# A change to a kernel

A Trainium2 kernel in Tile for eight cores. Each change is traced through the code before it is run; then its result is given, and at the end why.

## The inputs

From the reference program:

~~~python
kernel_name = 'mk_seq_preln_d1_jaxref_r8_17adc1'
~~~

The reference program's inputs, by name, type and shape, before any split over the cores:

~~~text
L0_attn_x: bfloat16 [2, 2048, 128]
L0_attn_w_q: bfloat16 [128, 128]
L0_attn_w_k: bfloat16 [128, 128]
L0_attn_w_v: bfloat16 [128, 128]
L0_attn_g_q: bfloat16 [8]
L0_attn_g_k: bfloat16 [8]
L0_attn_w_o: bfloat16 [128, 128]
L0_attn_b_o: bfloat16 [128]
L0_attn_gamma: bfloat16 [128]
L0_attn_beta: bfloat16 [128]
L0_ffn_switch_w: bfloat16 [128, 8]
L0_ffn_switch_b: bfloat16 [8]
L0_ffn_w1: bfloat16 [8, 128, 512]
L0_ffn_b1: bfloat16 [8, 512]
L0_ffn_w2: bfloat16 [8, 512, 128]
L0_ffn_b2: bfloat16 [8, 128]
~~~

## The kernel

This version passes the check below. Lines that stand in the diff are not repeated here, as marked.

~~~python
# ... lines 1 to 3 stand in the diff
from concourse import mybir
F32 = mybir.dt.float32
F16 = mybir.dt.float16
BF16 = mybir.dt.bfloat16
I32 = mybir.dt.int32
U32 = mybir.dt.uint32
# ... lines 10 to 23 stand in the diff
    return ap.unsqueeze(axis).to_broadcast(shape)
def kernel(tc, ins, outs):
    nc = tc.nc
# ... lines 27 to 47 stand in the diff
        wp = st.enter_context(tc.sbuf_pool(name="work", bufs=2))
        psS = st.enter_context(tc.psum_pool(name="psS", bufs=2))
# ... lines 50 to 81 stand in the diff
        SY.dma_start(out=bo[:], in_=ins["L0_attn_b_o"].rearrange("(o d) -> o d", o=1))
        sw = cp.tile([P, 8], BF16, name="sw")
        SY.dma_start(out=sw[:], in_=ins["L0_ffn_switch_w"][:, :])
        sb = cp.tile([1, 8], BF16, name="sb")
        SY.dma_start(out=sb[:], in_=ins["L0_ffn_switch_b"].rearrange("(o d) -> o d", o=1))
        b1 = cp.tile([8, 512], BF16, name="b1")
        SY.dma_start(out=b1[:], in_=ins["L0_ffn_b1"][:, :])
        b2 = cp.tile([8, P], BF16, name="b2")
        SY.dma_start(out=b2[:], in_=ins["L0_ffn_b2"][:, :])
        w1 = cp.tile([P, 8, 512], BF16, name="w1")
        w2 = cp.tile([P, 4, 8, P], BF16, name="w2")
        for e in range(8):
            SY.dma_start(out=w1[:, e], in_=ins["L0_ffn_w1"][e])
# ... lines 95 to 392 stand in the diff
~~~

## The check

Each version is built for the chip and then run in the instruction-level simulator with its race detector on. The run must end, and the outputs must be finite and agree with the reference within bounds. A version can fail by a data race, a semaphore race, a deadlock, NaN or inf, wrong values, a read of memory that it has not written, or a refusal by the build. The simulator fills memory that was never written with NaN and refuses most reads of bytes that still belong to an earlier tile. Tile gives a tile its slot at its first write; tiles of one tag take their slots in the order in which the code first writes them, while other ready work may be reordered; a deadlock over slots is found when the kernel is built.

## Change 1, to the kernel above

~~~diff
--- before.py
+++ after.py
@@ -1,3 +1,4 @@
+import contextlib
 import numpy as np
 import concourse.bass as bass
 import concourse.tile as tile
@@ -10,14 +11,12 @@
 ALU = mybir.AluOpType
 AF = mybir.ActivationFunctionType
 AX = mybir.AxisListType
+ET = mybir.EngineType
 N_CORES = 8
 P = 128
 EPS = 1e-5
 NT = 16
-GT = 2
-NG = 2
-GQ = GT * P
-VP = 4 * P + 8
+GROUPS = ((0, 2), (2, 1), (3, 1))
 def input_shard_spec():
     return {"L0_attn_x": ("core_a", None, None)}
 def bc(ap, axis, shape):
@@ -27,21 +26,18 @@
     x_d = ins["L0_attn_x"]
     out_d = outs[0]
     V, S, G, T, SY = nc.vector, nc.scalar, nc.gpsimd, nc.tensor, nc.sync
-    S.preload_act_table_set("gelu_apprx_tanh_and_others")
-    ident_np = np.eye(P, dtype=np.float16)
     hmask = np.kron(np.eye(16, dtype=np.float32), np.ones((8, 8), np.float32))
     hsel = np.kron(np.eye(16, dtype=np.float32), np.ones((8, 1), np.float32))
     mmask = np.zeros((P, 4), np.float32)
     for p in range(P):
         mmask[p, (p // 8) % 4] = 1.0
     iota8 = np.tile(np.arange(8, dtype=np.float32)[None, :], (P, 1))
-    cf = nc.inline_tensor(np.concatenate([hmask, hsel, mmask, iota8], 1).astype(np.float32))
-    ci = nc.inline_tensor(ident_np)
+    cf = nc.inline_tensor(np.concatenate([np.eye(P), hmask, hsel, mmask, iota8], 1).astype(np.float32))
+    ci = nc.inline_tensor(np.eye(P, dtype=np.float16))
     selnp = np.zeros((8, 8 * P), np.float16)
     for e in range(8):
         selnp[e, e * P:(e + 1) * P] = 1.0
     cs = nc.inline_tensor(selnp)
-    import contextlib
     st = contextlib.ExitStack()
     with st:
         cp = st.enter_context(tc.sbuf_pool(name="const", bufs=1))
@@ -50,32 +46,32 @@
         psO = st.enter_context(tc.psum_pool(name="psO", bufs=1))
         psM = st.enter_context(tc.psum_pool(name="psM", bufs=1))
         pid = SY.partition_id()
-        xt = []
+        xo = cp.tile([P, 4, P], BF16, name="xo")
+        xk = [xo]
+        for j in range(1, 4):
+            xk.append(cp.tile([P, 4, P], BF16, name=f"xk{j}"))
         for j in range(4):
-            t = cp.tile([P, 4, P], BF16, name=f"xt{j}")
             off = SY.snap(((pid + j) & 3) * 512, min_val=0, max_val=1536)
-            SY.dma_start(out=t[:], in_=x_d[0, bass.ds(off, 512), :].rearrange("(p t) d -> p t d", t=4))
-            xt.append(t)
+            src = x_d[0, bass.ds(off, 512), :].rearrange("(p t) d -> p t d", t=4)
+            SY.dma_start(out=xk[j][:], in_=src)
         ident = cp.tile([P, P], F16, name="ident")
         S.dma_start(out=ident[:], in_=ci[:, :])
-        cft = cp.tile([P, 156], F32, name="cft")
+        wqk = cp.tile([P, 3, P], BF16, name="wqk")
+        S.dma_start(out=wqk[:, 0], in_=ins["L0_attn_w_q"][:, :])
+        G.dma_start(out=wqk[:, 1], in_=ins["L0_attn_w_k"][:, :])
+        cft = cp.tile([P, 284], F32, name="cft")
         S.dma_start(out=cft[:], in_=cf[:, :])
-        hm_t, hs_t, mm_t, io_t = cft[:, 0:128], cft[:, 128:144], cft[:, 144:148], cft[:, 148:156]
+        id32, hm_t, hs_t = cft[:, 0:128], cft[:, 128:256], cft[:, 256:272]
+        mm_t, io_t = cft[:, 272:276], cft[:, 276:284]
         gb = cp.tile([P, 4], BF16, name="gb")
-        S.dma_start(out=gb[:, 0:1], in_=ins["L0_attn_gamma"].rearrange("(p o) -> p o", o=1))
-        S.dma_start(out=gb[:, 1:2], in_=ins["L0_attn_beta"].rearrange("(p o) -> p o", o=1))
-        wk = cp.tile([P, P], BF16, name="wk")
-        wq = cp.tile([P, P], BF16, name="wq")
-        wv = cp.tile([P, P], BF16, name="wv")
+        G.dma_start(out=gb[:, 0:1], in_=ins["L0_attn_gamma"].rearrange("(p o) -> p o", o=1))
+        G.dma_start(out=gb[:, 1:2], in_=ins["L0_attn_beta"].rearrange("(p o) -> p o", o=1))
+        for c, nm in ((2, "L0_attn_g_q"), (3, "L0_attn_g_k")):
+            G.dma_start(out=gb[:, c:c + 1], in_=ins[nm].rearrange("(a d) -> a d", a=1).to_broadcast([16, 8]))
+        G.dma_start(out=wqk[:, 2], in_=ins["L0_attn_w_v"][:, :])
         wo = cp.tile([P, P], BF16, name="wo")
-        G.dma_start(out=wk[:], in_=ins["L0_attn_w_k"][:, :])
-        G.dma_start(out=wq[:], in_=ins["L0_attn_w_q"][:, :])
-        G.dma_start(out=wv[:], in_=ins["L0_attn_w_v"][:, :])
-        for c, nm in ((2, "L0_attn_g_q"), (3, "L0_attn_g_k")):
-            for h in range(16):
-                pass
-            G.dma_start(out=gb[:, c:c + 1], in_=ins[nm].rearrange("(a d) -> a d", a=1).to_broadcast([16, 8]))
         G.dma_start(out=wo[:], in_=ins["L0_attn_w_o"][:, :])
+        wq, wk, wv = wqk[:, 0], wqk[:, 1], wqk[:, 2]
         sel = cp.tile([8, 8, P], F16, name="sel")
         SY.dma_start(out=sel[:].rearrange("a b c -> a (b c)"), in_=cs[:, :])
         bo = cp.tile([1, P], BF16, name="bo")
@@ -95,298 +91,427 @@
         for e in range(8):
             SY.dma_start(out=w2[:, :, e], in_=ins["L0_ffn_w2"][e].rearrange("(c p) d -> p c d", p=P))
         gbf = cp.tile([P, 4], F32, name="gbf")
-        V.tensor_copy(gbf[:], gb[:])
         ones = cp.tile([1, P], BF16, name="ones")
-        V.memset(ones[:], 1.0)
-        bdq = cp.tile([P, P], BF16, name="bdq")
-        V.tensor_scalar(bdq[:], hm_t, gbf[:, 2:3], None, op0=ALU.mult)
-        bdk = cp.tile([P, 16], BF16, name="bdk")
-        V.tensor_scalar(bdk[:], hs_t, gbf[:, 3:4], None, op0=ALU.mult)
+        bdq = cp.tile([P, P], F16, name="bdq")
+        bdk = cp.tile([P, 16], F16, name="bdk")
+        hmb = cp.tile([P, P], BF16, name="hmb")
         KT = cp.tile([P, NT, P], F16, name="KT")
         Qm = cp.tile([P, 4, 512], F16, name="Qm")
         gq = cp.tile([P, 512], F32, name="gq")
-        Vp = [cp.tile([P, 4, P], F16, name=f"Vp{k}") for k in range(NT)]
-        for k in range(NT):
-            G.memset(Vp[k][:].rearrange("a b c -> a (b c)"), 0.0)
+        Vp = [cp.tile([P, 4 * 136], F16, name=f"Vp{k}") for k in range(NT)]
         NTB = 4
-        Tb = [cp.tile([P, 6, 258], F16, name=f"Tb{k}") for k in range(NTB)]
-        for t in Tb:
-            G.memset(t[:, :, 256:258], 1.0)
-        def rsqrt(out, src, shape, tag, iters=2):
-            y = wp.tile(shape, F32, name=f"rs_y{tag}")
-            a = wp.tile(shape, F32, name=f"rs_a{tag}")
-            V.tensor_scalar(y[:].bitcast(I32), src.bitcast(I32), -0.5, float(0x5F3759DF), op0=ALU.mult, op1=ALU.add)
+        Tb = [cp.tile([P, 1548], F16, name=f"Tb{k}") for k in range(2 * NTB)]
+        mv = cp.tile([P, NT, 2], F32, name="mv")
+        rs = cp.tile([P, 2, NT], F32, name="rs")
+        vr = cp.tile([P, NT], F32, name="vr")
+        every = [cp.tile([P, 8, n * P], BF16, name=f"every{g}") for g, (_, n) in enumerate(GROUPS)]
+        k_done, v_done, q_done = set(), set(), set()
+        def newton(out, src, shape, tag, iters=2):
+            w = src.shape[-1] if len(shape) == 2 else None
+            y = wp.tile(shape, F32, name=f"rs_y{tag}")[:]
+            a = wp.tile(shape, F32, name=f"rs_a{tag}")[:]
+            if w is not None:
+                y, a = y[:, 0:w], a[:, 0:w]
+            V.tensor_scalar(y.bitcast(I32), src.bitcast(I32), -0.5, float(0x5F3759DF), op0=ALU.mult, op1=ALU.add)
             for it in range(iters):
-                dst = out if it == iters - 1 else y[:]
-                V.tensor_tensor(a[:], y[:], y[:], op=ALU.mult)
-                V.scalar_tensor_tensor(a[:], a[:], -0.5, src, op0=ALU.mult, op1=ALU.mult)
-                V.scalar_tensor_tensor(dst, a[:], 1.5, y[:], op0=ALU.add, op1=ALU.mult)
-        def prologue(j):
-            first = j == 0
-            x = xt[j]
-            bst = wp.tile([P, 4, 6], F32, name="bst")
-            mv = wp.tile([P, 4, 2], F32, name="mv")
-            for t in range(4):
-                V.bn_stats(bst[:, t], x[:, t])
-                V.bn_aggr(mv[:, t], bst[:, t])
-            yield
-            ab = wp.tile([P, 2, 4], F32, name="ab")
-            V.tensor_scalar(ab[:, 0], mv[:, :, 1], 1.0 + EPS, EPS * EPS, op0=ALU.mult, op1=ALU.add)
-            V.tensor_scalar(ab[:, 1], mv[:, :, 1], EPS, None, op0=ALU.add)
-            rs = wp.tile([P, 2, 4], F32, name="rs")
-            rsqrt(rs[:], ab[:], [P, 2, 4], "a")
-            yield
+                dst = out if it == iters - 1 else y
+                V.tensor_tensor(a, y, y, op=ALU.mult)
+                V.scalar_tensor_tensor(a, a, -0.5, src, op0=ALU.mult, op1=ALU.mult)
+                V.scalar_tensor_tensor(dst, a, 1.5, y, op0=ALU.add, op1=ALU.mult)
+        def sqrt_recip(out, src, shape, tag):
+            y = wp.tile(shape, F32, name=f"sq_y{tag}")
+            S.activation(y[:], src, AF.Sqrt)
+            V.reciprocal(out, y[:])
+        def xtile(k):
+            return xk[k // 4][:, k % 4]
+        def stats(k0, n, use_act):
+            bst = wp.tile([P, n, 6], F32, name=f"bst{n}")
+            for t in range(n):
+                V.bn_stats(bst[:, t], xtile(k0 + t))
+                V.bn_aggr(mv[:, k0 + t], bst[:, t])
+            ab = wp.tile([P, 2, n], F32, name=f"ab{n}")
+            V.tensor_scalar(ab[:, 0], mv[:, k0:k0 + n, 1], 1.0 + EPS, EPS * EPS, op0=ALU.mult, op1=ALU.add)
+            V.tensor_scalar(ab[:, 1], mv[:, k0:k0 + n, 1], EPS, None, op0=ALU.add)
+            if use_act:
+                sqrt_recip(rs[:, :, k0:k0 + n], ab[:], [P, 2, n], f"s{n}")
+            else:
+                newton(rs[:, :, k0:k0 + n], ab[:], [P, 2, n], f"s{n}")
+            return ab
+        def vscale(k0, n, ab):
+            V.tensor_tensor(vr[:, k0:k0 + n], ab[:, 0], rs[:, 0, k0:k0 + n], op=ALU.mult)
+            V.tensor_tensor(vr[:, k0:k0 + n], vr[:, k0:k0 + n], rs[:, 1, k0:k0 + n], op=ALU.mult)
+        def chunk(k0, n, qn, first, psum, xnT=None):
+            W = n * P
             xs = wp.tile([P, 4, P], F16, name="xs")
-            for t in range(4):
-                V.tensor_scalar(xs[:, t], x[:, t], mv[:, t, 0:1], rs[:, 0, t:t + 1], op0=ALU.subtract, op1=ALU.mult)
-            vr = wp.tile([P, 4], F32, name="vr")
-            V.tensor_tensor(vr[:], ab[:, 0], rs[:, 0], op=ALU.mult)
-            V.tensor_tensor(vr[:], vr[:], rs[:, 1], op=ALU.mult)
-            yield
+            for t in range(n):
+                k = k0 + t
+                V.tensor_scalar(xs[:, t], xtile(k), mv[:, k, 0:1], rs[:, 0, k:k + 1], op0=ALU.subtract, op1=ALU.mult)
+            yield
+            pT = psum().bitcast(F16)[:, 0:W]
+            for t in range(n):
+                T.transpose(pT[:, t * P:(t + 1) * P], xs[:, t], ident[:])
+            if xnT is None:
+                xnT = wp.tile([P, 512], F16, name="xnT")
+            xsT = wp.tile([P, 512], F16, name="xsT")
+            V.tensor_scalar(xnT[:, 0:W], pT, gbf[:, 0:1], gbf[:, 1:2], op0=ALU.mult, op1=ALU.add)
+            if not first:
+                V.tensor_copy(xsT[:, 0:W], pT)
+            yield
+            projs = [("q", wq), ("k", wk)] if qn else [("k", wk)]
+            pk = {}
+            if len(projs) * W <= 512:
+                bank = psum()
+                for c, (nm, w) in enumerate(projs):
+                    pk[nm] = bank[:, c * W:(c + 1) * W]
+                whole = bank[:, 0:len(projs) * W]
+            assert len(projs) * W <= 512
+            LW = len(projs) * W
+            for nm, w in projs:
+                T.matmul(pk[nm], lhsT=w, rhs=xnT[:, 0:W], start=True, stop=True)
+            sq = wp.tile([P, 512], BF16, name="sq")
+            kc = wp.tile([P, 512], F32, name="kc")
             if first:
-                big1 = psS.tile([P, 3, 512], F32, name="S")
-                big2 = psS.tile([P, 3, 512], F32, name="S")
-                slots = [big1[:, 0], big1[:, 1], big1[:, 2], big2[:, 0], big2[:, 1], big2[:, 2]]
-                def ps():
-                    return slots.pop(0)
+                S.activation(sq[:, 0:LW], whole, AF.Square)
+                V.tensor_copy(kc[:, 0:LW], whole)
+                S.copy(xsT[:, 0:W], pT)
             else:
-                def ps():
-                    m = psM.tile([P, 512], F32, name="M")
-                    return m[:]
-            pT = ps().bitcast(F16)[:, 0:512]
-            for t in range(4):
-                T.transpose(pT[:, t * P:(t + 1) * P], xs[:, t], ident[:])
-            xnT = wp.tile([P, 512], F16, name="xnT")
-            xsT = wp.tile([P, 512], F16, name="xsT")
-            V.tensor_scalar(xnT[:], pT, gbf[:, 0:1], gbf[:, 1:2], op0=ALU.mult, op1=ALU.add)
-            (S.copy if first else V.tensor_copy)(xsT[:], pT)
-            yield
-            def norm(w, tag):
-                pk = ps()
-                for t in range(4):
-                    T.matmul(pk[:, t * P:(t + 1) * P], lhsT=xnT[:, t * P:(t + 1) * P], rhs=w[:], start=True, stop=True)
-                sq = wp.tile([P, 512], F32, name=f"sq{tag}")
-                S.activation(sq[:], pk, AF.Square)
-                ss = wp.tile([P, 64], F32, name=f"ss{tag}")
-                V.tensor_reduce(ss[:], sq[:].rearrange("p (a d) -> p a d", d=8), axis=AX.X, op=ALU.add)
-                V.tensor_scalar(ss[:], ss[:], 1e-24, None, op0=ALU.max)
-                rn = wp.tile([P, 64], F32, name=f"rn{tag}")
-                rsqrt(rn[:], ss[:], [P, 64], "n" + tag)
-                kh = wp.tile([P, 4, P], F16, name=f"kh{tag}")
+                V.tensor_copy(kc[:, 0:LW], whole)
+                V.tensor_tensor(sq[:, 0:LW], whole, kc[:, 0:LW], op=ALU.mult)
+            yield
+            pss = psum()[:, 0:LW]
+            T.matmul(pss, lhsT=hmb[:], rhs=sq[:, 0:LW], start=True, stop=True)
+            rn = wp.tile([P, 512], F32, name="rn")
+            nrm = wp.tile([P, 512], F16, name="nrm")
+            if first:
+                rt = wp.tile([P, 512], F32, name="rt")
+                S.activation(rt[:, 0:LW], pss, AF.Sqrt)
+                S.preload_act_table_set("gelu_apprx_tanh_and_others")
+                V.reciprocal(rn[:, 0:LW], rt[:, 0:LW])
+            else:
+                ss = wp.tile([P, 512], F32, name="ss")
+                V.tensor_scalar(ss[:, 0:LW], pss, 1e-24, None, op0=ALU.max)
+                newton(rn[:, 0:LW], ss[:, 0:LW], [P, 512], "n")
+            kn = KT[:, k0:k0 + n].rearrange("p a b -> p (a b)")
+            off = LW - W
+            V.scalar_tensor_tensor(kn, rn[:, off:LW], 1e12, kc[:, off:LW], op0=ALU.min, op1=ALU.mult)
+            k_done.update(range(k0, k0 + n))
+            if qn:
+                q_done.add(k0)
+                V.scalar_tensor_tensor(nrm[:, 0:W], rn[:, 0:W], 1e12, kc[:, 0:W], op0=ALU.min, op1=ALU.mult)
+                for m in range(4):
+                    V.tensor_scalar(Qm[:, m, k0 * P:(k0 + qn) * P], nrm[:, 0:W], mm_t[:, m:m + 1], None, op0=ALU.mult)
+            yield
+            if not first:
+                for _ in range(3):
+                    yield
+            pz = psum()
+            for t in range(n):
+                T.matmul(pz[:, t * 16:(t + 1) * 16], lhsT=KT[:, k0 + t], rhs=bdk[:], start=True, stop=True)
+            g = wp.tile([P, 4, 16], F32, name="g")
+            S.activation(g[:, 0:n].rearrange("p t h -> p (t h)"), pz[:, 0:n * 16], AF.Tanh, scale=0.5)
+            V.tensor_scalar(g[:, 0:n], g[:, 0:n], 0.1875, 0.3125, op0=ALU.mult, op1=ALU.add)
+            V.tensor_tensor(g[:, 0:n], g[:, 0:n], bc(vr[:, k0:k0 + n], 2, [P, n, 16]), op=ALU.mult)
+            yield
+            pv = psum()
+            for t in range(n):
+                T.matmul(pv[:, t * P:(t + 1) * P], lhsT=xsT[:, t * P:(t + 1) * P], rhs=wv, start=True, stop=True)
+            for t in range(n):
                 V.tensor_tensor(
-                    kh[:].rearrange("p t (h d) -> p (t h) d", d=8),
-                    pk.rearrange("p (a d) -> p a d", d=8),
-                    bc(rn[:], 2, [P, 64, 8]), op=ALU.mult)
-                return kh
-            if first:
-                qh = norm(wq, "q")
-            kh = norm(wk, "k")
-            yield
-            pkT = ps().bitcast(F16)[:, 0:512]
-            for t in range(4):
-                T.transpose(pkT[:, t * P:(t + 1) * P], kh[:, t], ident[:])
-            V.tensor_copy(KT[:, 4 * j:4 * j + 4].rearrange("p a b -> p (a b)"), pkT)
-            if first:
-                pqT = ps().bitcast(F16)[:, 0:512]
-                for t in range(4):
-                    T.transpose(pqT[:, t * P:(t + 1) * P], qh[:, t], ident[:])
-                for m in range(4):
-                    V.tensor_scalar(Qm[:, m], pqT, mm_t[:, m:m + 1], None, op0=ALU.mult)
-                pg = ps()
-                for m in range(4):
-                    T.matmul(pg, lhsT=bdq[:], rhs=Qm[:, m], start=(m == 0), stop=(m == 3))
-                S.activation(gq[:], pg, AF.Tanh, scale=0.5)
-                V.tensor_scalar(gq[:], gq[:], 0.375, 0.625, op0=ALU.mult, op1=ALU.add)
-            yield
-            pz = psM.tile([P, 512], F32, name="M")
-            for t in range(4):
-                T.matmul(pz[:, t * 16:(t + 1) * 16], lhsT=KT[:, 4 * j + t], rhs=bdk[:], start=True, stop=True)
-            g = wp.tile([P, 4, 16], F32, name="g")
-            S.activation(g[:].rearrange("p t h -> p (t h)"), pz[:, 0:64], AF.Tanh, scale=0.5)
-            V.tensor_scalar(g[:], g[:], 0.1875, 0.3125, op0=ALU.mult, op1=ALU.add)
-            V.tensor_tensor(g[:], g[:], bc(vr[:], 2, [P, 4, 16]), op=ALU.mult)
-            pv = psM.tile([P, 512], F32, name="M")
-            for t in range(4):
-                T.matmul(pv[:, t * P:(t + 1) * P], lhsT=xsT[:, t * P:(t + 1) * P], rhs=wv[:], start=True, stop=True)
-            yield
-            for t in range(4):
-                dst = Vp[4 * j + t][:].rearrange("p m c -> p (m c)")
-                for m in range(4):
-                    V.tensor_tensor(
-                        Vp[4 * j + t][:, m].rearrange("p (i r) -> p i r", r=32)[:, :, 8 * m:8 * m + 8],
-                        pv[:, t * P:(t + 1) * P].rearrange("p (i r) -> p i r", r=32)[:, :, 8 * m:8 * m + 8],
-                        bc(g[:, t].rearrange("p (i m) -> p i m", m=4)[:, :, m], 2, [P, 4, 8]), op=ALU.mult)
+                    Vp[k0 + t][:].rearrange("p (m r) -> p m r", m=4)[:, :, 0:128]
+                    .rearrange("p m (i r) -> p m i r", r=32)[:, :, :, 0:8],
+                    pv[:, t * P:(t + 1) * P].rearrange("p (i m d) -> p m i d", i=4, m=4),
+                    bc(g[:, t].rearrange("p (i m) -> p m i", m=4), 3, [P, 4, 4, 8]), op=ALU.mult)
+                v_done.add(k0 + t)
+            yield
+            if qn:
+                qgate(k0, W, psum)
                 yield
-        every = cp.tile([P, NG, 8, GT * P], BF16, name="every")
-        def ffn(gi, O):
-            q0 = gi * GQ
-            aT = wp.tile([P, GQ], F16, name="aT")
-            cs_ = wp.tile([P, 1], F32, name="cs")
-            V.tensor_copy(cs_[:], O[:, 256:257])
-            V.scalar_tensor_tensor(aT[:], O[:, 0:GQ], cs_[:, 0:1], gq[:, q0:q0 + GQ], op0=ALU.add, op1=ALU.mult)
-            yield
-            po = psM.tile([P, 512], F32, name="M")
+        def qgate(k0, W, psum):
+            pg = psum()
+            for m in range(4):
+                T.matmul(pg[:, 0:W], lhsT=bdq[:], rhs=Qm[:, m, k0 * P:k0 * P + W], start=(m == 0), stop=(m == 3))
+            gs = gq[:, k0 * P:k0 * P + W]
+            S.activation(gs, pg[:, 0:W], AF.Tanh, scale=0.5)
+            V.tensor_scalar(gs, gs, 0.375, 0.625, op0=ALU.mult, op1=ALU.add)
+        def queries(k0, n, xnT):
+            W = n * P
+            pq = mbank()[:, 0:W]
+            T.matmul(pq, lhsT=wq, rhs=xnT[:, 0:W], start=True, stop=True)
+            kc = wp.tile([P, 512], F32, name="kc")
+            sq = wp.tile([P, 512], BF16, name="sq")
+            V.tensor_copy(kc[:, 0:W], pq)
+            V.tensor_tensor(sq[:, 0:W], pq, kc[:, 0:W], op=ALU.mult)
+            yield
+            yield
+            pss = mbank()[:, 0:W]
+            T.matmul(pss, lhsT=hmb[:], rhs=sq[:, 0:W], start=True, stop=True)
+            rn = wp.tile([P, 512], F32, name="rn")
+            ss = wp.tile([P, 512], F32, name="ss")
+            nrm = wp.tile([P, 512], F16, name="nrm")
+            V.tensor_scalar(ss[:, 0:W], pss, 1e-24, None, op0=ALU.max)
+            newton(rn[:, 0:W], ss[:, 0:W], [P, 512], "n")
+            V.scalar_tensor_tensor(nrm[:, 0:W], rn[:, 0:W], 1e12, kc[:, 0:W], op0=ALU.min, op1=ALU.mult)
+            for m in range(4):
+                V.tensor_scalar(Qm[:, m, k0 * P:k0 * P + W], nrm[:, 0:W], mm_t[:, m:m + 1], None, op0=ALU.mult)
+            for _ in range(5):
+                yield
+            qgate(k0, W, mbank)
+            q_done.add(k0)
+            yield
+        def mbank():
+            m = psM.tile([P, 512], F32, name="M")
+            return m[:]
+        def ffn(gi, O, last):
+            t0, GT = GROUPS[gi]
+            GQ = GT * P
+            q0 = t0 * P
+            if last:
+                banks = []
+                def psum():
+                    if not banks:
+                        big = psS.tile([P, 3, 512], F32, name="S")
+                        banks.extend([big[:, 0], big[:, 1], big[:, 2]])
+                    return banks.pop(0)
+            else:
+                psum = mbank
+            aT = wp.tile([P, 256], F16, name="aT")
+            csm = wp.tile([P, 1], F32, name="csm")
+            V.tensor_copy(csm[:], O[:, GQ:GQ + 1])
+            V.scalar_tensor_tensor(aT[:, 0:GQ], O[:, 0:GQ], csm[:, 0:1], gq[:, q0:q0 + GQ], op0=ALU.add, op1=ALU.mult)
+            yield
+            po = psum()
             for t in range(GT):
                 T.matmul(po[:, t * P:(t + 1) * P], lhsT=aT[:, t * P:(t + 1) * P], rhs=wo[:], start=True, stop=False)
                 T.matmul(po[:, t * P:(t + 1) * P], lhsT=ones[:], rhs=bo[:], start=False, stop=True)
-            x2 = wp.tile([P, GT, P], F32, name="x2")
-            V.tensor_tensor(x2[:].rearrange("p t d -> p (t d)"), po[:, 0:GQ],
-                            xt[0][:, GT * gi:GT * gi + GT].rearrange("p t d -> p (t d)"), op=ALU.add)
-            yield
-            bst = wp.tile([P, GT, 6], F32, name="fbst")
-            mv = wp.tile([P, GT, 2], F32, name="fmv")
+            x2 = wp.tile([P, 2, P], F32, name="x2")
+            V.tensor_tensor(x2[:, 0:GT].rearrange("p t d -> p (t d)"), po[:, 0:GQ],
+                            xo[:, t0:t0 + GT].rearrange("p t d -> p (t d)"), op=ALU.add)
+            yield
+            bst = wp.tile([P, 2, 6], F32, name="fbst")
+            fmv = wp.tile([P, 2, 2], F32, name="fmv")
             for t in range(GT):
                 V.bn_stats(bst[:, t], x2[:, t])
-                V.bn_aggr(mv[:, t], bst[:, t])
-            ve = wp.tile([P, GT], F32, name="fve")
-            V.tensor_scalar(ve[:], mv[:, :, 1], EPS, None, op0=ALU.add)
-            rs = wp.tile([P, GT], F32, name="frs")
-            rsqrt(rs[:], ve[:], [P, GT], "f", iters=3)
-            tn = wp.tile([P, GT, P], F16, name="tn")
-            for t in range(GT):
-                V.tensor_scalar(tn[:, t], x2[:, t], mv[:, t, 0:1], rs[:, t:t + 1], op0=ALU.subtract, op1=ALU.mult)
-            yield
-            pT = psM.tile([P, 512], F32, name="M")
-            pT16 = pT[:].bitcast(F16)
-            for t in range(GT):
-                T.transpose(pT16[:, t * P:(t + 1) * P], tn[:, t], ident[:])
-            tT = wp.tile([P, GQ], F16, name="tT")
-            V.tensor_copy(tT[:], pT16[:, 0:GQ])
-            yield
-            pl = psM.tile([P, 512], F32, name="M")
+                V.bn_aggr(fmv[:, t], bst[:, t])
+            ve = wp.tile([P, 2], F32, name="fve")
+            V.tensor_scalar(ve[:, 0:GT], fmv[:, 0:GT, 1], EPS, None, op0=ALU.add)
+            frs = wp.tile([P, 2], F32, name="frs")
+            if last:
+                sqrt_recip(frs[:, 0:GT], ve[:, 0:GT], [P, GT], "f")
+                S.preload_act_table_set("gelu_apprx_tanh_and_others")
+            else:
+                newton(frs[:, 0:GT], ve[:, 0:GT], [P, GT], "f", iters=3)
+            tn = wp.tile([P, 2, P], F16, name="tn")
+            for t in range(GT):
+                V.tensor_scalar(tn[:, t], x2[:, t], fmv[:, t, 0:1], frs[:, t:t + 1], op0=ALU.subtract, op1=ALU.mult)
+            yield
+            yield
+            yield
+            pT = psum().bitcast(F16)
+            for t in range(GT):
+                T.transpose(pT[:, t * P:(t + 1) * P], tn[:, t], ident[:])
+            tT = wp.tile([P, 256], F16, name="tT")
+            V.tensor_copy(tT[:, 0:GQ], pT[:, 0:GQ])
+            yield
+            pl = psum()
             for t in range(GT):
                 T.matmul(pl[:, t * 8:(t + 1) * 8], lhsT=tT[:, t * P:(t + 1) * P], rhs=sw[:], start=True, stop=False)
                 T.matmul(pl[:, t * 8:(t + 1) * 8], lhsT=ones[:], rhs=sb[:], start=False, stop=True)
-            lg = wp.tile([P, GT, 8], F32, name="lg")
-            V.tensor_copy(lg[:].rearrange("p t e -> p (t e)"), pl[:, 0:GT * 8])
-            yield
-            mx = wp.tile([P, GT, 8], F32, name="mx")
-            ix = wp.tile([P, GT, 8], U32, name="ix")
-            ixf = wp.tile([P, GT], F32, name="ixf")
-            mk = wp.tile([P, GT, 8], F16, name="mk")
+            lg = wp.tile([P, 2, 8], F32, name="lg")
+            V.tensor_copy(lg[:, 0:GT].rearrange("p t e -> p (t e)"), pl[:, 0:GT * 8])
+            mx = wp.tile([P, 2, 8], F32, name="mx")
+            ix = wp.tile([P, 2, 8], U32, name="ix")
+            ixf = wp.tile([P, 2], F32, name="ixf")
+            mk = wp.tile([P, 2, 8], F16, name="mk")
             for t in range(GT):
                 V.max(mx[:, t], lg[:, t])
                 V.max_index(ix[:, t], mx[:, t], lg[:, t])
-            V.tensor_copy(ixf[:], ix[:, :, 0])
+            V.tensor_copy(ixf[:, 0:GT], ix[:, 0:GT, 0])
             for t in range(GT):
                 V.tensor_scalar(mk[:, t], io_t, ixf[:, t:t + 1], None, op0=ALU.is_equal)
             yield
-            pm = psM.tile([P, 512], F32, name="M")
-            pm16 = pm[:].bitcast(F16)
-            for t in range(GT):
-                T.transpose(pm16[0:8, t * P:(t + 1) * P], mk[:, t], ident[:])
-            mT = wp.tile([8, GQ], F16, name="mT")
-            V.tensor_copy(mT[:], pm16[0:8, 0:GQ])
-            yield
-            Xe = wp.tile([P, 8, GQ], F16, name="Xe")
-            for e2 in range(4):
-                pb = psM.tile([P, 512], F32, name="M")
-                for e in range(2):
-                    T.matmul(pb[:, e * GQ:(e + 1) * GQ], lhsT=sel[:, 2 * e2 + e], rhs=mT[:], start=True, stop=True)
-                V.tensor_tensor(Xe[:, 2 * e2:2 * e2 + 2], pb[:].rearrange("p (e q) -> p e q", e=2),
-                                bc(tT[:], 1, [P, 2, GQ]), op=ALU.mult)
+            yield
+            pm = psum().bitcast(F16)
+            for t in range(GT):
+                T.transpose(pm[0:8, t * P:(t + 1) * P], mk[:, t], ident[:])
+            mT = wp.tile([8, 256], F16, name="mT")
+            V.tensor_copy(mT[:, 0:GQ], pm[0:8, 0:GQ])
+            yield
+            Xe = wp.tile([P, 8, GQ], F16, name=f"Xe{GT}")
+            ne = 512 // GQ
+            for e0 in range(0, 8, ne):
+                pb = psum()
+                for e in range(ne):
+                    T.matmul(pb[:, e * GQ:(e + 1) * GQ], lhsT=sel[:, e0 + e], rhs=mT[:, 0:GQ], start=True, stop=True)
+                V.tensor_tensor(Xe[:, e0:e0 + ne], pb.rearrange("p (e q) -> p e q", e=ne),
+                                bc(tT[:, 0:GQ], 1, [P, ne, GQ]), op=ALU.mult)
                 yield
-            z = wp.tile([P, GT, 8], F32, name="z")
-            V.tensor_tensor(z[:], lg[:], mx[:, :, 0:1].to_broadcast([P, GT, 8]), op=ALU.subtract)
-            th = wp.tile([P, GT, 8], F32, name="th")
-            S.activation(th[:], z[:], AF.Tanh, scale=0.5)
-            dn = wp.tile([P, GT, 8], F32, name="dn")
-            V.tensor_scalar(dn[:], th[:], -1.0, 1.0, op0=ALU.mult, op1=ALU.add)
-            V.reciprocal(dn[:], dn[:])
-            V.scalar_tensor_tensor(dn[:], th[:], 1.0, dn[:], op0=ALU.add, op1=ALU.mult)
-            pr = wp.tile([P, GT], F32, name="pr")
-            V.tensor_reduce(pr[:], dn[:], axis=AX.X, op=ALU.add)
-            V.reciprocal(pr[:], pr[:])
-            mp = wp.tile([P, GT, 8], F32, name="mp")
-            V.tensor_tensor(mp[:], mk[:], bc(pr[:], 2, [P, GT, 8]), op=ALU.mult)
-            yield
-            gT = wp.tile([P, 4, GQ], F16, name="gT")
-            for c2 in range(2):
-                ph = psM.tile([P, 512], F32, name="M")
-                for c in range(2):
-                    fc = 2 * c2 + c
+            z = wp.tile([P, 2, 8], F32, name="z")
+            V.tensor_tensor(z[:, 0:GT], lg[:, 0:GT], mx[:, 0:GT, 0:1].to_broadcast([P, GT, 8]), op=ALU.subtract)
+            th = wp.tile([P, 2, 8], F32, name="th")
+            S.activation(th[:, 0:GT], z[:, 0:GT], AF.Tanh, scale=0.5)
+            dn = wp.tile([P, 2, 8], F32, name="dn")
+            V.tensor_scalar(dn[:, 0:GT], th[:, 0:GT], -1.0, 1.0, op0=ALU.mult, op1=ALU.add)
+            V.reciprocal(dn[:, 0:GT], dn[:, 0:GT])
+            V.scalar_tensor_tensor(dn[:, 0:GT], th[:, 0:GT], 1.0, dn[:, 0:GT], op0=ALU.add, op1=ALU.mult)
+            pr = wp.tile([P, 2], F32, name="pr")
+            V.tensor_reduce(pr[:, 0:GT], dn[:, 0:GT], axis=AX.X, op=ALU.add)
+            V.reciprocal(pr[:, 0:GT], pr[:, 0:GT])
+            mp = wp.tile([P, 2, 8], F32, name="mp")
+            V.tensor_tensor(mp[:, 0:GT], mk[:, 0:GT], bc(pr[:, 0:GT], 2, [P, GT, 8]), op=ALU.mult)
+            gT = wp.tile([P, 4, 256], F16, name="gT")
+            nf = 512 // GQ
+            nf = min(nf, 2)
+            for c0 in range(0, 4, nf):
+                ph = psum()
+                for c in range(nf):
+                    fc = c0 + c
                     o = ph[:, c * GQ:(c + 1) * GQ]
-                    T.matmul(o, lhsT=b1[:, fc * P:(fc + 1) * P], rhs=mT[:], start=True, stop=False)
+                    T.matmul(o, lhsT=b1[:, fc * P:(fc + 1) * P], rhs=mT[:, 0:GQ], start=True, stop=False)
                     for e in range(8):
                         T.matmul(o, lhsT=w1[:, e, fc * P:(fc + 1) * P], rhs=Xe[:, e], start=False, stop=(e == 7))
+                        if e == 3 and not last:
+                            yield
+                    if not last:
+                        yield
+                S.activation(gT[:, c0:c0 + nf, 0:GQ], ph[:, 0:nf * GQ].rearrange("p (a b) -> p a b", a=nf),
+                             AF.Gelu_apprx_tanh)
+                if not last:
                     yield
-                S.activation(gT[:, 2 * c2:2 * c2 + 2].rearrange("p a b -> p (a b)"), ph[:], AF.Gelu_apprx_tanh)
-                yield
-            fin = wp.tile([P, GT, P], BF16, name="fin")
-            for t in range(GT):
-                pb2 = psM.tile([P, 512], F32, name="M")
+            fin = wp.tile([P, 2, P], BF16, name="fin")
+            for t in range(GT):
+                pb2 = psum()
                 T.matmul(pb2[:, 0:P], lhsT=mT[:, t * P:(t + 1) * P], rhs=b2[:], start=True, stop=True)
                 acc = wp.tile([P, P], F32, name="acc")
                 V.scalar_tensor_tensor(acc[:], pb2[:, 0:P], pr[:, t:t + 1], x2[:, t], op0=ALU.mult, op1=ALU.add)
-                yield
+                if not last:
+                    yield
                 for hf in range(2):
-                    py = psM.tile([P, 512], F32, name="M")
+                    py = psum()
                     for fc in range(4):
-                        T.matmul(py[:], lhsT=gT[:, fc, t * P:(t + 1) * P],
+                        T.matmul(py, lhsT=gT[:, fc, t * P:(t + 1) * P],
                                  rhs=w2[:, fc, 4 * hf:4 * hf + 4].rearrange("p e d -> p (e d)"),
                                  start=(fc == 0), stop=(fc == 3))
+                        if fc == 1 and not last:
+                            yield
                     for e in range(4):
                         ee = 4 * hf + e
                         dst = fin[:, t] if ee == 7 else acc[:]
                         V.scalar_tensor_tensor(dst, py[:, e * P:(e + 1) * P], mp[:, t, ee:ee + 1], acc[:],
                                                op0=ALU.mult, op1=ALU.add)
-                    yield
-            with tc.collective(replica_groups=[list(range(N_CORES))], shared_outs=[every[:, gi]], sems=1) as cc:
+                    if not last:
+                        yield
+                        yield
+            ev = every[gi]
+            with tc.collective(replica_groups=[list(range(N_CORES))], shared_outs=[ev[:]], sems=1) as cc:
                 (recv,) = cc.sems
-                inc = cc.remote_dma_broadcast_einops(every[:, gi], fin[:].rearrange("p t d -> p (t d)"),
+                inc = cc.remote_dma_broadcast_einops(ev[:], fin[:, 0:GT].rearrange("p t d -> p (t d)"),
                                                      remote_sem=recv, repeat="R p f -> S p R f")
-                cc.wait_inc(recv, inc, acquire=[every[:, gi]])
+                cc.wait_inc(recv, inc, acquire=[ev[:]])
             ov = out_d.rearrange("b s d -> (b s) d").rearrange("(r p t) d -> p r t d", r=8, t=4)
-            for r in range(8):
-                SY.dma_start(out=ov[:, r, GT * gi:GT * gi + GT],
-                             in_=every[:, gi, r].rearrange("p (t d) -> p t d", t=GT))
-            yield
-        for _ in prologue(0):
-            pass
-        bg = []
-        for j in range(1, 4):
-            bg.append(prologue(j))
-        def step(n=1):
-            for _ in range(n):
-                while bg:
-                    try:
-                        next(bg[0])
-                        break
-                    except StopIteration:
-                        bg.pop(0)
-        ntb = 0
-        for gi in range(NG):
-            O = psO.tile([P, 512], F32, name="O")
-            units = [(kt, mp, i) for kt in range(NT) for mp in range(2) for i in range(4)]
-            batches = [units[a:a + 3] for a in range(0, len(units), 3)]
-            def av(bt, Tt):
-                for u, (kt, mp, i) in enumerate(bt):
-                    for mm in range(2):
-                        m = 2 * mp + mm
-                        T.matmul(O[32 * i:32 * i + 32, 0:257], lhsT=Vp[kt][:, m, 32 * i:32 * i + 32],
-                                 rhs=Tt[:, 2 * u + mm, 0:257],
-                                 start=(kt == 0 and m == 0), stop=(kt == NT - 1 and m == 3),
-                                 tile_position=(0, 32 * i))
-            pend = None
-            for bi, bt in enumerate(batches):
+            SY.dma_start(out=ov[:, :, t0:t0 + GT], in_=ev[:].rearrange("p r (t d) -> p r t d", t=GT))
+            yield
+        with tc.manual_schedule(engines={ET.PE, ET.Activation}):
+            V.memset(ones[:], 1.0)
+            V.tensor_copy(gbf[:], gb[:])
+            for t in Tb:
+                G.memset(t[:, :], 1.0)
+            for k in range(NT):
+                G.memset(Vp[k][:], 0.0)
+            ab0 = stats(0, 2, True)
+            V.tensor_copy(hmb[:], hm_t)
+            V.tensor_scalar(bdk[:], hs_t, gbf[:, 3:4], None, op0=ALU.mult)
+            V.tensor_scalar(bdq[:], hm_t, gbf[:, 2:3], None, op0=ALU.mult)
+            big1 = psS.tile([P, 3, 512], F32, name="S")
+            big2 = psS.tile([P, 3, 512], F32, name="S")
+            slots = [big1[:, 0], big1[:, 1], big2[:, 0]]
+            c0 = chunk(0, 2, 2, True, lambda: slots.pop(0) if slots else mbank())
+            for _ in range(4):
+                next(c0)
+            vscale(0, 2, ab0)
+            def rest_stats():
+                ab = stats(2, 2, False)
+                vscale(2, 2, ab)
+                yield
+                ab = stats(4, 12, False)
+                vscale(4, 12, ab)
+                yield
+            rs_gen = rest_stats()
+            next(rs_gen)
+            xnT1 = cp.tile([P, 256], F16, name="xnT1")
+            bg = [c0, chunk(2, 2, 0, False, mbank, xnT1), rs_gen]
+            for j in range(1, 4):
+                bg.append(chunk(4 * j, 4, 0, False, mbank))
+            bg.append(queries(2, 2, xnT1))
+            def step(n=1):
+                for _ in range(n):
+                    while bg:
+                        try:
+                            next(bg[0])
+                            break
+                        except StopIteration:
+                            bg.pop(0)
+            todo = []
+            for gi, (t0, GT) in enumerate(GROUPS):
+                GQ = GT * P
+                mw = 512 // GQ
+                units = [(kt, mp, i) for kt in range(NT) for mp in range(4 // mw) for i in range(4)]
+                for a in range(0, len(units), 3):
+                    todo.append((gi, units[a:a + 3], a == 0, a + 3 >= len(units)))
+            Os = {}
+            def qk(idx):
+                gi, bt, _, _ = todo[idx]
+                t0, GT = GROUPS[gi]
+                GQ = GT * P
+                mw = 512 // GQ
+                while any(kt not in k_done for kt, _, _ in bt) or (t0 // 2 * 2) not in q_done:
+                    step(1)
                 s = psS.tile([P, 3, 512], F32, name="S")
                 for u, (kt, mp, i) in enumerate(bt):
                     T.matmul(s[:, u], lhsT=KT[32 * i:32 * i + 32, kt],
-                             rhs=Qm[32 * i:32 * i + 32, 2 * mp:2 * mp + 2, gi * GQ:(gi + 1) * GQ],
+                             rhs=Qm[32 * i:32 * i + 32, mw * mp:mw * mp + mw, t0 * P:t0 * P + GQ],
                              start=True, stop=True, tile_position=(32 * i, 0))
-                Tt = Tb[ntb % NTB]
-                ntb += 1
-                n = len(bt)
-                S.activation(Tt[:, 0:2 * n, 0:256], s[:, 0:n].rearrange("p u (m q) -> p (u m) q", m=2),
+                return s
+            def act(idx, s):
+                gi, bt, _, _ = todo[idx]
+                GQ = GROUPS[gi][1] * P
+                mw = 512 // GQ
+                n = len(bt) * mw
+                Tt = Tb[idx % NTB + (0 if GQ == 256 else NTB)][:, 0:6 * 258 if GQ == 256 else 12 * 129].rearrange("p (a b) -> p a b", b=258 if GQ == 256 else 129)
+                S.activation(Tt[:, 0:n, 0:GQ], s[:, 0:len(bt)].rearrange("p u (m q) -> p (u m) q", m=mw),
                              AF.Tanh, bias=-15.0 * 0.27, scale=15.0)
-                if pend is not None:
-                    av(*pend)
-                pend = (bt, Tt)
+                return Tt
+            def av(idx, Tt):
+                gi, bt, fst, lst = todo[idx]
+                GQ = GROUPS[gi][1] * P
+                mw = 512 // GQ
+                while any(kt not in v_done for kt, _, _ in bt):
+                    step(1)
+                if fst:
+                    Ot = psO.tile([P, 512], F32, name="O")
+                    Os[gi] = Ot
+                O = Os[gi]
+                for u, (kt, mp, i) in enumerate(bt):
+                    for mm in range(mw):
+                        m = mw * mp + mm
+                        T.matmul(O[32 * i:32 * i + 32, 0:GQ + 1],
+                                 lhsT=Vp[kt][:, m * 128 + 32 * i:m * 128 + 32 * i + 32],
+                                 rhs=Tt[:, mw * u + mm, 0:GQ + 1],
+                                 start=(kt == 0 and m == 0), stop=(kt == NT - 1 and m == 3),
+                                 tile_position=(0, 32 * i))
+                if lst:
+                    last = gi == len(GROUPS) - 1
+                    bg.append(ffn(gi, O, last))
+                    next(bg[-1])
+            s_cur = qk(0)
+            prev = None
+            for idx in range(len(todo)):
+                Tt = act(idx, s_cur)
+                if idx + 1 < len(todo):
+                    s_cur = qk(idx + 1)
                 step(1)
-            av(*pend)
-            if gi < NG - 1:
-                bg.append(ffn(gi, O))
+                if prev is not None:
+                    av(*prev)
+                prev = (idx, Tt)
+            av(*prev)
+            while bg:
                 step(1)
-            else:
-                for _ in ffn(gi, O):
-                    pass
~~~

### Trace

1. Hunks in order.
 - Header: `contextlib` moves up; `GROUPS = ((0, 2), (2, 1), (3, 1))` replaces two equal groups.
 - Constants: `cf` gains an identity, 284 columns; the early table preload goes.
 - Loads: `xt` becomes `xk`/`xo`; q, k and v weights share `wqk`; queues are shuffled.
 - Buffers: `Vp` is flat 544, `Tb` is 8 tiles of 1548, `mv`/`rs`/`vr` become constants, `every` is one tile per group.
 - `prologue` becomes `stats`, `vscale`, `chunk`, `queries`, `qgate`; q and k are projected already transposed.
 - `ffn` takes group sizes 2, 1, 1; the last one takes PSUM from tag "S".
 - Main: `manual_schedule` on PE and Activation, QK one batch ahead of AV, generators in `bg`.

2. Constants. 128+128+16+4+8 = 284 matches `cft`; `hm_t` is 128:256, `hs_t` 256:272, `mm_t` 272:276, `io_t` 276:284. `id32` is never read. `gbf`, `hmb`, `bdk`, `bdq`, `ones` are each written in the code ahead of `c0`'s first use.

3. PSUM space. psS is 2×3 banks, psO 1, psM 1: 8 of 8.

4. Chunk 0, k0=0, n=2, W=256. `slots` holds big1[0], big1[1], big2[0]. Four `next` calls take pT, bank and pss from these, and end after KT[0:2], Qm columns 0:256 and `q_done.add(0)`. LW=512 fills one bank: q in 0:256, k in 256:512. Does k's `start=True` hurt q? It clears only written bits, and q is already complete in a single matmul; the Trainium skill's PSUM page says data is kept. `off = 256` selects k. Later pz, pv and pg come from `mbank`.

5. Transposed norm. `lhsT=w, rhs=xnT` gives [out channel, token]. `hmb` is block-diagonal 8×8 ones, so pss holds the head sum on every channel row, and `rn*kc` is normalized K in KT's layout. `V.tensor_tensor(sq, whole, kc)` has one PSUM input, which the PSUM page permits. ACT Square and the DVE copy share one bank, ACT copy and the DVE `tensor_scalar` into xnT another; these are ordinary tracked accesses and get serialized by bank. bf16 squares add roughly a tenth of a percent to a norm.

6. Data readiness. `next(rs_gen)` computes stats(2,2) and vscale(2,2) before chunk(2,2). `bg` is c0, chunk 2, rs_gen, chunks 4, 8, 12, queries; the second rs_gen step does stats(4,12) before chunk 4 reads `mv[:, 4]`. `newton` with a 3-D shape uses the whole tile; with [P,512] it cuts to `src.shape[-1]`; with [P,GT] likewise. For chunk 2, xnT1 [P,256] is written in full, and `queries` reads exactly 256.

7. V layout. A write lands at m*136+32i+d = m*128+32i+(8m+d). A read takes m*128+32i..+32, so head m sits at offset 8m inside block i, as the masked Q requires. The largest write is 408+96+7 = 511, below 544. Every other read byte was zeroed by `G.memset(Vp[k][:], 0.0)`. The tensor_tensor has three free dimensions (4,4,8), within the three-dimensional pattern the instruction has. pv's view "(i m d) -> m i d" and g's "(i m) -> m i" agree.

8. Tb. 6*258 = 12*129 = 1548. Group 0 uses tiles 0–3, the others 4–7. ACT writes 0:GQ of each row, so column GQ keeps 1.0; the AV read is 0:GQ+1. Does the 129 stride start rows at odd element offsets? Yes, at a multiple of 2 bytes, legal for fp16 by the SBUF alignment rule.

9. Attention loops. Group 0: mw=2, 128 units, 43 batches, the last with 2 units. Groups 1 and 2: mw=4, `range(1)`, 64 units, 22 batches, the last with 1. Total 87. The Qm slice is 2×256 or 4×128 = 512 columns. Within a batch each unit has its own bank, so its row tiles do not share one. In O, `start` happens once per column quadrant at kt=0, m=0; `stop` at kt=15, m=3, reached in both mw cases.

10. Could the in-order PE deadlock over "S"? big1 and big2 are first written before s(0); big1's readers all precede it in code. s(idx+1) needs act(idx-1), traced two calls earlier. act(idx) overwriting Tb needs av(idx-4), already traced. Every wait points backward.

11. Could "M" block? Only `bg[0]` advances, and a newly appended ffn's early `next` performs two DVE operations without a PSUM bank. Each mbank tile's readers are emitted before the next mbank call, including ph, whose yields lie inside its own group. No second M tile can come between.

12. O with one buffer: group 1's first av rewrites it. The code runs `next(bg[-1])` straight after the last av, so csm and aT read O earlier in the code. aT has two buffers: ffn 0 steps from idx 44; it has 38 yields (1+1+3+1+2+1+4+10+14+1), and ffn 1 is appended at idx 65 after 22 further steps, when ffn 0's aT is long consumed. By ffn 2, 43 steps have passed, so ffn 0 has ended. Two live aT at most.

13. Query readiness: for t0=2 and t0=3, `t0 // 2 * 2` is 2, added after qgate has written gq 256:512. The `while` in qk steps until then, and bg still holds `queries`, so it ends. v_done loops likewise find their chunk in bg.

14. Last ffn. The bank sequence is po pT pl / pm pb pb / ph ph pb2 / py py; the third big tile waits for the first's readers (x2, tT, lg), all earlier. Xe: ne=4, two passes. nf=min(4,2)=2, covering four chunks. Sqrt then the gelu preload stay in ACT order.

15. Output. `ev` [P, 8, n*P] is acquired by `wait_inc` before the store; each tile is broadcast once, so no reuse between groups. The store's t0:t0+GT ranges 0:2, 2:3, 3:4 cover all four token slots. Group 2's `fin[:, 0:1]` is fully written.

16. Space: constants near 90 KiB, work near 65 KiB, well under 208 KiB.

17. Remaining doubt: `tc.manual_schedule` around a collective is not described by the Trainium skill, and near-tie routing could respond to bf16 squares. No printed line fails. The riskiest new access is the single O buffer's rewrite, closed by `next(bg[-1])`. The forecast is a pass.

Verdict before the run: it passes the check (chance of passing: 80 in 100).

### Result

The version passed the check.

## Why change 1 passed

A near version read memory that it had not written, or went out of bounds:

~~~text
concourse.bass_interp.WorkerFailure: Worker process crashed during simulation: 1 (exit code 1), 2 (exit code 1), 3 (exit code 1), 4 (exit code 1), 5 (exit code 1), 6 (exit code 1), 7 (exit code 1), 8 (exit code 1)
Worker 1 raised RuntimeError: Attempt to read data for sbuf tensor KT_172 (id: 28) accessed memory that's uninitialized
(The other workers' errors are in this exception's `raised`, and on stderr.)
~~~

From that version to this one (the hunks that bear on the fault; 7 others are left out):

~~~diff
--- before.py
+++ after.py
@@ -101,18 +101,22 @@
         Vp = [cp.tile([P, 4 * 136], F16, name=f"Vp{k}") for k in range(NT)]
         NTB = 4
-        Tb = [cp.tile([P, 1548], F16, name=f"Tb{k}") for k in range(NTB)]
+        Tb = [cp.tile([P, 1548], F16, name=f"Tb{k}") for k in range(2 * NTB)]
         mv = cp.tile([P, NT, 2], F32, name="mv")
         rs = cp.tile([P, 2, NT], F32, name="rs")
         vr = cp.tile([P, NT], F32, name="vr")
         every = [cp.tile([P, 8, n * P], BF16, name=f"every{g}") for g, (_, n) in enumerate(GROUPS)]
+        k_done, v_done, q_done = set(), set(), set()
         def newton(out, src, shape, tag, iters=2):
-            y = wp.tile(shape, F32, name=f"rs_y{tag}")
-            a = wp.tile(shape, F32, name=f"rs_a{tag}")
-            V.tensor_scalar(y[:].bitcast(I32), src.bitcast(I32), -0.5, float(0x5F3759DF), op0=ALU.mult, op1=ALU.add)
+            w = src.shape[-1] if len(shape) == 2 else None
+            y = wp.tile(shape, F32, name=f"rs_y{tag}")[:]
+            a = wp.tile(shape, F32, name=f"rs_a{tag}")[:]
+            if w is not None:
+                y, a = y[:, 0:w], a[:, 0:w]
+            V.tensor_scalar(y.bitcast(I32), src.bitcast(I32), -0.5, float(0x5F3759DF), op0=ALU.mult, op1=ALU.add)
             for it in range(iters):
-                dst = out if it == iters - 1 else y[:]
-                V.tensor_tensor(a[:], y[:], y[:], op=ALU.mult)
-                V.scalar_tensor_tensor(a[:], a[:], -0.5, src, op0=ALU.mult, op1=ALU.mult)
-                V.scalar_tensor_tensor(dst, a[:], 1.5, y[:], op0=ALU.add, op1=ALU.mult)
+                dst = out if it == iters - 1 else y
+                V.tensor_tensor(a, y, y, op=ALU.mult)
+                V.scalar_tensor_tensor(a, a, -0.5, src, op0=ALU.mult, op1=ALU.mult)
+                V.scalar_tensor_tensor(dst, a, 1.5, y, op0=ALU.add, op1=ALU.mult)
         def sqrt_recip(out, src, shape, tag):
             y = wp.tile(shape, F32, name=f"sq_y{tag}")
@@ -190,5 +195,7 @@
             off = LW - W
             V.scalar_tensor_tensor(kn, rn[:, off:LW], 1e12, kc[:, off:LW], op0=ALU.min, op1=ALU.mult)
+            k_done.update(range(k0, k0 + n))
             if qn:
+                q_done.add(k0)
                 V.scalar_tensor_tensor(nrm[:, 0:W], rn[:, 0:W], 1e12, kc[:, 0:W], op0=ALU.min, op1=ALU.mult)
                 for m in range(4):
@@ -427,4 +464,6 @@
                 GQ = GT * P
                 mw = 512 // GQ
+                while any(kt not in k_done for kt, _, _ in bt) or (t0 // 2 * 2) not in q_done:
+                    step(1)
                 s = psS.tile([P, 3, 512], F32, name="S")
                 for u, (kt, mp, i) in enumerate(bt):
~~~

Attention and the background chunks interleave at build time, so `qk` must be emitted after the chunk that writes its `KT` tile. Tile orders a read only behind writes already emitted.

Fixed pacing is too slow for this. After the four `next(c0)` calls only `KT[0:2]` is written. `c0` needs three more steps and `chunk(2, 2, ...)` writes `KT[2:4]` in its fourth, so at step 7. Batch 5 holds units 15 to 17 and first needs kt=2, but `qk(5)` is emitted after only four `step(1)` calls. The near version's `qk` has no such `while`, so nothing held its reads back; these counts use the passing version's generators, since part of the near version is not printed. Its message, "sbuf tensor KT_172 ... uninitialized", names the tensor; that batch 5 is the failing read is likely, since the message does not name the instruction.

The passing version adds `while any(kt not in k_done for kt, _, _ in bt) or (t0 // 2 * 2) not in q_done: step(1)`. `k_done.update(range(k0, k0 + n))` follows the write of `kn`, so `qk(5)` first emits three more steps. The loop ends because the needed chunk is still in `bg`.

The `v_done` loop does the same for `Vp`. Without it AV would read memset zeros, giving wrong values and no such message (not run). The deciding rule comes from the code and the message: a read must be emitted after its write.

On a chip. No chip run of this version is shown, and a pass in the simulator leaves that open.

The trace in hindsight. Step 13 decided it: "The `while` in qk steps until then", with the `v_done` loops. It treated that `while` only as a query guard and never counted when `KT[2]` is written against when batch 5 reads it, which is the risk the near version shows. Step 17 put the `O` rewrite first instead.

One clause of step 1 is false: QK is emitted two batches ahead of AV, not one, since each pass emits `act(idx)`, `qk(idx + 1)` and then AV for idx-1. Nothing later in the trace rests on it, and step 10 uses the right order. Recounted and right: 43+22+22 = 87 batches, 38 yields, 22 and 43 steps, 511 as the last `Vp` write.

Step 17's doubts about `tc.manual_schedule` around a collective and about routing under bf16 squares are settled for this simulator run only. Step 5's size for the bf16 error was an estimate, and step 16's space total was rough.

To carry over. Where generators emit producers at a fixed pace beside a consuming loop, count the steps emitted before the first read of each tile against the step that writes it, or find the loop that forces the producer out first.
